# A change to a kernel

A Trainium2 kernel in raw Bass. Each change is traced through the code before it is run; then its result is given, and at the end why.

## The inputs

The reference program's inputs, by name, type and shape:

~~~text
x: float32 [4, 512, 512]
ctx_1024: float32 [4, 512, 256]
g_xattn: float32 [2]
g_ffn: float32 [2]
L0_xattn_in_proj_w: float32 [512, 256]
L0_xattn_conv_w: float32 [512, 1, 4]
L0_xattn_conv_b: float32 [512]
L0_xattn_x_proj_w: float32 [48, 512]
L0_xattn_dt_proj_w: float32 [512, 16]
L0_xattn_dt_proj_b: float32 [512]
L0_xattn_A_log: float32 [512, 16]
L0_xattn_D: float32 [512]
L0_ffn_w1: float32 [2048, 512]
L0_ffn_w2: float32 [512, 2048]
L1_xattn_Wq: float32 [128, 256]
L1_xattn_bq: float32 [128]
L1_xattn_Wk: float32 [128, 256]
L1_xattn_bk: float32 [128]
L1_ffn_proj1: float32 [2048, 512]
L1_ffn_proj1_bias: float32 [2048]
L1_ffn_proj2: float32 [512, 2048]
L1_ffn_proj2_bias: float32 [512]
L1_ffn_gate_w: float32 [512, 8]
~~~

## The kernel

This version passes the check below. Parts that the changes do not touch are left out, as marked.

~~~python
from contextlib import ExitStack
import numpy as np
import concourse.bass as bass
from concourse import mybir
F32 = mybir.dt.float32
BF16 = mybir.dt.bfloat16
ALU = mybir.AluOpType
ACT = mybir.ActivationFunctionType
AX = mybir.AxisListType
P = 128
B = 4
L = 512
D = 512
C = 256
FF = 2048
NS = 16
R = 16
TAPS = 4
T = L // P
J = D // P
KC = C // P
FT = FF // P
FC = FF // 512
HALF = 2
W = HALF * L
HN = NS * (J // HALF)
SCANBUFS = 3
DECAYBUFS = 3
RING = 4
PAD = TAPS - 1
LN_EPS = 1e-5
Q_EPS = 1e-5
MAGIC = 1.5 * 2.0 ** 23
# ... lines 34 to 46 stand in the diff
        self.sem, self.per, self.n = sem, per, 0
    def start(self):
        assert self.n in (0, self.per), (self.n, self.per)
        self.n = 0
    def link(self, eng, b, ins):
        self.n += 1
        ins.then_inc(self.sem, 1)
        eng.wait_ge(self.sem, b * self.per + self.n)
def program(nc, x_d, ctxT_d, ipw_d, xpw_d, dtw_d, pch_d, w1_d, w2_d, wqk_d, bqk_d, ffn_d, b1_d, b2_d, gate_d,
            ident_d, identb_d, pick_d, out_d):
    with ExitStack() as ctx:
        def sb(name, shape, dt=F32):
            return ctx.enter_context(nc.sbuf_tensor(name, shape, dt))
        def sem(name):
            return ctx.enter_context(nc.semaphore(name))
        banks = [ctx.enter_context(nc.psum_tensor(f"bank{i}", [P, 512], F32)) for i in range(8)]
        ident = sb("ident", [P, P])
# ... lines 64 to 69 left out
        dtw = sb("dtw", [R, D])
        pch = sb("pch", [P, J, PC_N])
# ... lines 72 to 76 left out
        gates = sb("gates", [P, 4])
# ... lines 78 to 80 left out
        wstat = sb("wstat", [P, 2, 4])
        ring = sb("ring", [P, RING, 2 * D])
        ctxT = sb("ctxT", [P, KC, L])
        xres = sb("xres", [P, T, D])
        xpad = sb("xpad", [P, 2, PAD + L])
        u = sb("u", [P, J, L])
        dt = sb("dt", [P, J, L])
        du = sb("du", [P, J, L])
        decay = sb("decay", [P, DECAYBUFS, HALF, L])
        work = sb("work", [P, SCANBUFS, HALF, L])
        bcast = sb("bcast", [P, 2, L])
# ... lines 92 to 98 stand in the diff
        qT = sb("qT", [P, J, L], BF16)
        zst = sb("zst", [P, J, 12])
        x1n = ccast[:, 0, :]
        q1 = sb("q1", [P, D], BF16)
        mst = sb("mst", [P, T, 16])
# ... lines 104 to 108 left out
        hq = sb("hq", [P, FF], BF16)
# ... lines 110 to 115 stand in the diff
        s_stage = sem("s_stage")
# ... lines 117 to 133 left out
        s_inprojc = sem("s_inprojc")
        s_conv = sem("s_conv")
        s_u = sem("s_u")
        s_xdbl = sem("s_xdbl")
        s_xd = sem("s_xd")
        s_split = sem("s_split")
        s_dtmm = sem("s_dtmm")
# ... lines 141 to 146 stand in the diff
        s_du = sem("s_du")
        s_accin = sem("s_accin")
# ... lines 149 to 151 left out
        s_dbu = sem("s_dbu")
        s_dbuP = sem("s_dbuP")
        s_scan = sem("s_scan")
        s_hc = sem("s_hc")
        s_acc = sem("s_acc")
        s_qkmm = sem("s_qkmm")
        s_qk = sem("s_qk")
        s_emm = sem("s_emm")
# ... lines 160 to 166 left out
        s_zs = sem("s_zs")
        s_y = sem("s_y")
        s_yT = sem("s_yT")
        s_x1 = sem("s_x1")
        s_x1st = sem("s_x1st")
        s_x1rs = sem("s_x1rs")
        s_q1 = sem("s_q1")
        s_q1T = sem("s_q1T")
        s_qT = sem("s_qT")
        s_mm1 = sem("s_mm1")
        s_gelu = sem("s_gelu")
# ... lines 178 to 193 left out
        s_fmm1 = sem("s_fmm1")
# ... lines 195 to 205 stand in the diff
        consts = (
            (ipw[:], ipw_d.rearrange("(k p) e -> p k e", p=P)),
            (pch[:], pch_d.rearrange("(j p) c -> p j c", p=P)),
# ... lines 209 to 216 left out
        def carry_wait(eng, name):
            eng.sem_inc(carried[name], 1)
# ... lines 219 to 255 left out
        def _(pe):
# ... lines 257 to 263 stand in the diff
                          start=True, stop=True).then_inc(s_bc, 1)
            def bcast_next(b, slot, which, i):
                if slot in SCAN_SLOTS and which < len(SCAN_SLOTS[slot]) and SCAN_SLOTS[slot][which] + 1 < NS:
# ... lines 267 to 272 left out
            def prep(b, prev, part):
                if part in (0, 1):
# ... lines 275 to 278 left out
                    for j in (2 * part, 2 * part + 1):
# ... lines 280 to 283 left out
                        for k in range(KC):
                            last = pe.matmul(banks[j % 2][:], ipw[:, k, j * P:(j + 1) * P], ctxT[:, k, :],
                                             start=k == 0, stop=k == KC - 1)
                        last.then_inc(s_inproj, 1)
                if part == 2:
                    pe.wait_ge(s_u, b + 1)
# ... lines 290 to 308 stand in the diff
                    last = pe.matmul(banks[1][:], wqk[:, k, i, :], ctxT[:, k, :], start=k == 0, stop=k == KC - 1)
                last.then_inc(s_qkmm, 1)
            def energies(b, j):
# ... lines 312 to 315 left out
                pe.matmul(banks[1][:], qk[:, 0, j * P:(j + 1) * P], qk[:, 1, :],
                          start=True, stop=True).then_inc(s_emm, 1)
# ... lines 318 to 329 stand in the diff
                    pe.wait_ge(s_q1, b * T + t + 1)
# ... lines 331 to 337 stand in the diff
            def up1(b, t):
                pe.wait_ge(s_qT, b * T + t + 1)
                for c in range(FC):
# ... lines 341 to 386 left out
            def attend(b, t):
                pe.wait_ge(s_xnTc, b * 2 * T + t + 1)
                if t == 0:
                    pe.wait_ge(s_gelu, b * T * FC + T * FC)
                    pe.wait_ge(s_att, b * J + J)
                if t == T - 1:
                    pe.wait_ge(s_x2, b * T + T)
                for k in range(J):
                    last = pe.matmul(banks[4 + t][:], xnT[:, k, t * P:(t + 1) * P], attT[:, k, :],
                                     start=k == 0, stop=k == J - 1)
                last.then_inc(s_xm, 1)
# ... lines 398 to 407 left out
            def f_down(b, f):
                if f < 0:
                    return
                pe.wait_ge(s_fgelu, b * FT + f + 1)
                if f == 0:
                    pe.wait_ge(s_x3, b * T + T)
                for t in range(T):
                    last = pe.matmul(banks[4 + t][:], hT[:, f % 4, t * P:(t + 1) * P], ring[:, f % RING, D:2 * D],
                                     start=f == 0, stop=f == FT - 1)
                last.then_inc(s_fmm2, 1)
            def pass_(b, scans, rest=True):
# ... lines 419 to 434 stand in the diff
                        if slot == ATT_LAST_SLOT:
# ... lines 436 to 438 left out
                    if rest:
                        if 1 <= slot <= T:
# ... lines 441 to 460 stand in the diff
                        if slot == QK_SLOT:
# ... lines 462 to 493 stand in the diff
                pe.matmul(banks[3][:, i:i + 1], ones[:], wsum[:, i:i + 1], start=True, stop=True).then_inc(s_wmean, 1)
# ... lines 495 to 502 left out
        def _(act):
# ... lines 504 to 513 left out
            def copy_next(b, slot, which, i):
                if slot in SCAN_SLOTS and which < len(SCAN_SLOTS[slot]) and SCAN_SLOTS[slot][which] + 1 < NS:
                    copy_bc(b, SCAN_SLOTS[slot][which] + 1, i)
            def decay_half(b, s):
                if s >= DECAYBUFS:
# ... lines 519 to 525 stand in the diff
                last.then_inc(s_decay, 1)
# ... lines 527 to 534 left out
            def prep(b, prev, part):
                if part in (0, 1):
                    for j in (2 * part, 2 * part + 1):
# ... lines 538 to 578 stand in the diff
                if prev is not None:
                    act.wait_ge(s_xm, prev * T + T)
                act.activation(attT[:, :, j * P:(j + 1) * P], banks[1][:].rearrange("p (k m) -> p k m", k=J),
                               ACT.Copy).then_inc(s_att, 1)
            def qk_copy(b, prev, i):
                act.wait_ge(s_qkmm, b * 2 + i + 1)
                act.activation(qk[:, i, :], banks[1][:], ACT.Identity, bias=bqk[:, i:i + 1]).then_inc(s_qk, 1)
            def energy_exp(b, j):
                act.wait_ge(s_emax, b * J + j + 1)
                if j:
# ... lines 589 to 609 stand in the diff
            def gelu1(b, t):
                for c in range(FC):
                    g = t * FC + c
                    act.wait_ge(s_mm1, b * T * FC + g + 1)
# ... lines 614 to 617 left out
            def norm_copy(b, i):
                act.wait_ge(s_xnT, b * 2 * T + i + 1)
                t = i % T
                if i >= T:
                    act.wait_ge(s_xm, b * T + t + 1)
                bank = 3 if i < T else 2 + i % 2
                act.activation(xnT[:, :, t * P:(t + 1) * P], banks[bank][:].rearrange("p (k l) -> p k l", k=J),
                               ACT.Copy).then_inc(s_xnTc, 1)
# ... lines 626 to 631 left out
            def f_gelu(b, f):
# ... lines 633 to 635 left out
                act.activation(hT[:, f % 4, :], banks[2 + f % 2][:], ACT.Gelu, bias=b1[:, f:f + 1]).then_inc(s_fgelu, 1)
# ... lines 637 to 652 stand in the diff
                        if slot == ATT_LAST_SLOT:
# ... lines 654 to 656 left out
                            qk_copy(m, prev, 0)
# ... lines 658 to 672 stand in the diff
                        if slot == QK_SLOT:
# ... lines 674 to 704 stand in the diff
            act.wait_ge(s_aneg, 1)
            act.activation(a_neg[:], a_neg[:], ACT.Copy, scale=-1.0).then_inc(s_aneg, 1)
# ... lines 707 to 712 left out
            def quantise(i, c):
                dst = (w1q if i == 0 else w2q)[:].rearrange("p a b -> p (a b)")
                act.wait_ge(s_wscaled, 4 * i + c + 1)
                act.activation(dst[:, c * FF:(c + 1) * FF], stage[:, c * FF:(c + 1) * FF], ACT.Copy,
                               bias=-MAGIC).then_inc(s_wq, 1)
# ... lines 718 to 722 left out
        def _(dve):
            def half_step(b, n, p):
# ... lines 725 to 742 left out
                dve.tensor_tensor(w3, w3, ccast[:, n % 2, :].unsqueeze(1).broadcast_to([P, HALF, L]),
                                  ALU.mult).then_inc(s_hc, 1)
            def prep(b, prev, part):
                if part == 0:
                    dve_p.start()
# ... lines 748 to 762 stand in the diff
                if part == 2:
# ... lines 764 to 790 stand in the diff
            def energy_max(b, slot):
                if slot in ATT_SLOTS:
                    j = ATT_SLOTS[slot]
                    dve.wait_ge(s_emm, b * J + j + 1)
                    dve.tensor_reduce(ast[:, j, 0:1], banks[1][:], AX.X, ALU.max, negate=True).then_inc(s_emax, 1)
            def mixer_last(b, prev, slot):
                if slot == ZSTAT_SLOT:
                    dve.wait_ge(s_x, b * 16 + 16)
                    for j in range(J):
                        dve_m.link(dve, b, dve.bn_stats(zst[:, j, 0:6], xres[:, j, :]))
                        carry_wait(dve, "dve")
                        dve.bn_aggr(zst[:, j, 6:8], zst[:, j, 0:6]).then_inc(s_zst, 1)
# ... lines 803 to 840 stand in the diff
                dve_m.link(dve, b, dve.reciprocal(ast[:, j, 2:3], ast[:, j, 1:2]))
                dve.tensor_scalar(ex[:], ex[:], ast[:, j, 2:3], None, ALU.mult).then_inc(s_eprob, 1)
            def norm(b, i):
                t = i % T
                st = fst[:, t, 8:18]
                dve_f.link(dve, b, dve.bn_stats(st[:, 0:6], xb[:, t, :]))
                carry_wait(dve, "dve")
                dve.bn_aggr(st[:, 6:8], st[:, 0:6]).then_inc(s_lnst, 1)
            def norm_apply(b, i):
                t = i % T
                st = fst[:, t, 8:18]
                dve.wait_ge(s_lnrs, b * 2 * T + i + 1)
                if i >= 2:
                    dve.wait_ge(s_xnT, b * 2 * T + i - 1)
                dve.tensor_scalar(xn[:, i % 2, :], xb[:, t, :], st[:, 6:7], st[:, 9:10],
                                  ALU.subtract, ALU.mult).then_inc(s_xn, 1)
# ... lines 857 to 883 left out
            def third(b, t):
                dve.wait_ge(s_xm, b * T + t + 1)
                dve.scalar_tensor_tensor(xb[:, t, :], banks[4 + t][:], gates[:, 1:2], xb[:, t, :],
                                         ALU.mult, ALU.add).then_inc(s_x3, 1)
                dve.wait_ge(s_x3, b * T + t + 1)
                norm(b, T + t)
# ... lines 890 to 903 left out
            def weight_scale(i, c):
                w = stage[:, c * FF:(c + 1) * FF]
                dve.wait_ge(s_wstat, i + 1)
                dve_w.link(dve, 0, dve.tensor_scalar(w, w, wstat[:, i, 1:2], 1.0, ALU.mult, ALU.min))
                dve.tensor_scalar(w, w, -1.0, MAGIC, ALU.max, ALU.add).then_inc(s_wscaled, 1)
            def weight_mean(i):
                dve.wait_ge(s_wmean, i + 1)
# ... lines 911 to 925 stand in the diff
                    dve_f.start()
# ... lines 927 to 941 stand in the diff
                            h_quant(b, slot)
                            if slot:
# ... lines 944 to 960 stand in the diff
                        if 1 <= slot < T:
                            norm_apply(b, slot - 1)
                        if slot < T:
# ... lines 964 to 973 stand in the diff
                        half(m, slot, 1, 1)
# ... lines 975 to 980 stand in the diff
            pass_(B - 1, False)
# ... lines 982 to 1003 stand in the diff
                carry_wait(pool, "pool")
                tally.link(pool, b, pool.tensor_scalar(tmp, var, eps, 1.0, ALU.add, ALU.mult))
                ins = pool.tensor_tensor(out, tmp, expo[:, 0:1], ALU.pow)
# ... lines 1007 to 1025 left out
            def half(b, slot, which, p):
                if slot in SCAN_SLOTS and which < len(SCAN_SLOTS[slot]):
                    n = SCAN_SLOTS[slot][which]
                    accumulate(b, n, p)
                    if p == 0 and n + 1 < NS:
                        state_input(b, n + 1)
# ... lines 1032 to 1045 left out
            def norm(b, i):
                st = fst[:, i % T, 8:18]
                pool.wait_ge(s_lnst, b * 2 * T + i + 1)
                rsqrt(pool_f, b, st[:, 8:9], st[:, 7:8], LN_EPS, st[:, 9:10], s_lnrs)
# ... lines 1050 to 1053 left out
            def bias(b, t):
                pool.wait_ge(s_xn, b * 2 * T + T + t + 1)
                if t == 0:
                    pool.wait_ge(s_b2, 1)
                pool.tensor_tensor(xb[:, t, :], xb[:, t, :], b2[:], ALU.add).then_inc(s_x3b, 1)
# ... lines 1059 to 1064 left out
            def weight_rms(i):
# ... lines 1066 to 1073 left out
                else:
                    pool.wait_ge(s_gates, 1)
                    carry_wait(pool, "pool")
# ... lines 1077 to 1085 stand in the diff
                if rest:
                    pool_f.start()
                if scans:
                    pool_m.start()
                for slot in range(SLOTS):
                    if rest:
                        if slot < T:
# ... lines 1093 to 1123 stand in the diff
                        half(m, slot, 1, 1)
# ... lines 1125 to 1137 left out
    xp = np.asarray(L0_xattn_x_proj_w)
    rank, rest = xp[:R].T, xp[R:].T
# ... lines 1140 to 1143 left out
    part = np.arange(P)[:, None]
# ... lines 1145 to 1174 left out
~~~

## The check

Each version is built for the chip and then run in the instruction-level simulator with its race detector on. The run must end, and the outputs must be finite and agree with the reference within bounds. A version can fail by a data race, a semaphore race, a deadlock, NaN or inf, wrong values, a read of memory that it has not written, or a refusal by the build. The simulator fills memory that was never written with NaN and refuses most reads of bytes that still belong to an earlier tile.

## Change 1, to the kernel above

~~~diff
--- before.py
+++ after.py
@@ -34,13 +34,15 @@
 SLOTS = 15
 PC_CONVW, PC_CONVB, PC_DTB, PC_D, PC_ALOG = 0, TAPS, TAPS + 1, TAPS + 2, TAPS + 3
 PC_N = TAPS + 3 + NS
-SCAN_SLOTS = {4: (0,), 5: (1,), 6: (2, 3), 7: (4, 5), 8: (6, 7), 9: (8, 9), 10: (10, 11), 11: (12, 13), 12: (14, 15)}
+SCAN_SLOTS = {4: (0,), 5: (1, 2), 6: (3, 4), 7: (5, 6), 8: (7, 8), 9: (9, 10), 10: (11, 12), 11: (13, 14), 12: (15,)}
 QK_SLOT = 6
 ATT_SLOTS = {7: 0, 8: 1, 9: 2, 10: 3}
 ATT_LAST_SLOT = 11
-ZSTAT_SLOT = 12
+ZSTAT_SLOT = 11
+ZS_SLOT = 12
 GATE_SLOT = 13
 QUANT_SLOT = 14
+DT_BANKS = (0, 1, 5, 6)
 FFN_SLOTS = {6 + i: (2 * i, 2 * i + 1) for i in range(FT // 2)}
 class Tally:
     def __init__(self, sem, per):
@@ -92,7 +94,7 @@
         ccast = sb("ccast", [P, 2, L])
         xd = sb("xd", [P, L])
         xd3 = sb("xd3", [P, L], BF16)
-        zs = bcast
+        sptmp = (work[:, 2, :, :], ccast[:])
         attT = sb("attT", [P, J, D])
         qk = xpad[:, :, PAD:]
         ex = xd
@@ -110,6 +112,7 @@
         hqT = sb("hqT", [P, FT, P], BF16)
         xn = sb("xn", [P, 2, D])
         hT = sb("hT", [P, 4, L])
+        zs = (xn, qk)
         fst = sb("fst", [P, T, 24])
         bf_bank = [banks[i][:, :].bitcast(BF16) for i in range(8)]
         s_const = sem("s_const")
@@ -141,6 +144,7 @@
         s_spabs = sem("s_spabs")
         s_spmax = sem("s_spmax")
         s_spexp = sem("s_spexp")
+        s_sptmp = sem("s_sptmp")
         s_spln = sem("s_spln")
         s_log = sem("s_log")
         s_dt = sem("s_dt")
@@ -195,11 +199,10 @@
         s_fgelu = sem("s_fgelu")
         s_fmm2 = sem("s_fmm2")
         s_x4 = sem("s_x4")
-        dve_p = Tally(sem("dve_p"), 3 * J + 4 + J)
+        dve_p = Tally(sem("dve_p"), 2 * J + 4 + 2)
         dve_m = Tally(sem("dve_m"), J + J + 8 * T)
         dve_f = Tally(sem("dve_f"), 6 * T)
         pool_s = Tally(sem("pool_s"), 0)
-        pool_p = Tally(sem("pool_p"), J)
         pool_m = Tally(sem("pool_m"), 2 * J + T)
         pool_f = Tally(sem("pool_f"), 2 * T)
         dve_w = Tally(sem("dve_w"), 0)
@@ -257,7 +260,7 @@
             def scan_bcast(b, n, i):
                 if n == 0 and i == 0:
                     pe.wait_ge(s_split, b + 1)
-                    pe.wait_ge(s_spmax, b * J + J - 1)
+                    pe.wait_ge(s_spmax, b * J + J)
                 else:
                     pe.wait_ge(s_bcc, b * 2 * NS + 2 * n + i)
                 pe.matmul(banks[0][:], pick[:, i * NS + n:i * NS + n + 1].broadcast_to([P, P]), xd3[:],
@@ -290,19 +293,14 @@
                     for j in range(J):
                         last = pe.matmul(banks[0][:], xpw[:, j, :], u[:, j, :], start=j == 0, stop=j == J - 1)
                     last.then_inc(s_xdbl, 1)
-                if part in (3, 4):
-                    if part == 3:
-                        pe.wait_ge(s_xd, b + 1)
-                    for j in (2 * (part - 3), 2 * (part - 3) + 1):
-                        if j >= 2:
-                            pe.wait_ge(s_spmax, b * J + j - 1)
-                        pe.matmul(banks[j % 2][:], dtw[:, j * P:(j + 1) * P], xd[0:R, :],
+                if part == 3:
+                    pe.wait_ge(s_xd, b + 1)
+                    if prev is not None:
+                        pe.wait_ge(s_gelu, prev * T * FC + T * FC)
+                    for j in range(J):
+                        pe.matmul(banks[DT_BANKS[j]][:], dtw[:, j * P:(j + 1) * P], xd[0:R, :],
                                   start=True, stop=True).then_inc(s_dtmm, 1)
-                if part == 4:
-                    scan_bcast(b, 0, 0)
-                    scan_bcast(b, 0, 1)
             def qk_products(b, prev, i):
-                pe.wait_ge(s_spmax, b * J + J)
                 if i:
                     pe.wait_ge(s_qk, b * 2 + 1)
                 for k in range(KC):
@@ -318,12 +316,12 @@
             def gate_transposes(b):
                 for t in range(T):
                     if t == 0:
-                        pe.wait_ge(s_y, b * J + J)
+                        pe.wait_ge(s_y, b * 2 + 2)
                         pe.wait_ge(s_att, b * J + J)
                     if t >= 2:
                         pe.wait_ge(s_x1, b * T + t - 1)
                     for j in range(J):
-                        last = pe.transpose(banks[t % 2][:, j * P:(j + 1) * P], u[:, j, t * P:(t + 1) * P], ident[:])
+                        last = pe.transpose(banks[(t + 1) % 2][:, j * P:(j + 1) * P], u[:, j, t * P:(t + 1) * P], ident[:])
                     last.then_inc(s_yT, 1)
             def q_transposes(b, ts):
                 for t in ts:
@@ -331,7 +329,7 @@
                     if t:
                         pe.wait_ge(s_qT, b * T + t)
                     else:
-                        pe.wait_ge(s_x1, b * T + T)
+                        pe.wait_ge(s_x1, b * T + T - 1)
                     for k in range(J):
                         last = pe.transpose(bf_bank[1][:, k * P:(k + 1) * P], q1[:, k * P:(k + 1) * P], identb[:])
                     last.then_inc(s_q1T, 1)
@@ -419,16 +417,25 @@
                 m, prev = (b + 1, b) if rest else (0, None)
                 for slot in range(SLOTS):
                     f0, f1 = FFN_SLOTS.get(slot, (FT, FT + 1))
+                    if scans and slot == 2:
+                        prep(m, prev, 2)
                     if rest:
                         if slot == 0:
                             up1(b, 0)
+                            q_transposes(b, (1,))
                         if 2 <= slot <= 4:
                             norm_transpose(b, slot - 2)
+                        if slot == 5:
+                            norm_transpose(b, 5)
                         if slot + 1 < T:
                             up1(b, slot + 1)
+                        if slot == 0:
+                            q_transposes(b, (2, 3))
                     if scans:
                         if slot in (0, 1, 3):
                             prep(m, prev, slot)
+                        if slot == 4:
+                            scan_bcast(m, 0, 1)
                         bcast_next(m, slot, 0, 0)
                         if slot in ATT_SLOTS and ATT_SLOTS[slot]:
                             att_transpose(m, ATT_SLOTS[slot] - 1)
@@ -441,20 +448,20 @@
                             down1(b, slot - 1)
                         if slot < T:
                             transpose_h(b, slot)
+                        if slot == 3:
+                            attend(b, 0)
                         if slot == 4:
-                            attend(b, 0)
-                        if slot == 5:
+                            attend(b, 1)
                             attend(b, 2)
-                            norm_transpose(b, 4)
+                            norm_transpose(b, 3)
+                            attend(b, 3)
                         if slot in FFN_SLOTS:
                             f_up(b, f0)
                     else:
                         weights(slot)
                     if scans:
-                        if slot == 2:
-                            prep(m, prev, 2)
                         if slot == 3:
-                            prep(m, prev, 4)
+                            scan_bcast(m, 0, 0)
                         bcast_next(m, slot, 0, 1)
                         if slot in ATT_SLOTS:
                             energies(m, ATT_SLOTS[slot])
@@ -462,32 +469,30 @@
                             qk_products(m, prev, 1)
                     if rest:
                         if slot == 4:
-                            attend(b, 1)
-                            norm_transpose(b, 3)
+                            norm_transpose(b, 4)
                         if slot == 5:
-                            attend(b, 3)
-                            for i in range(T + 1, 2 * T):
-                                norm_transpose(b, i)
+                            norm_transpose(b, 6)
                         if slot in FFN_SLOTS:
                             f_up(b, f1)
                     if scans:
                         bcast_next(m, slot, 1, 0)
+                    if rest and slot >= 6:
+                        f_down(b, f0 - 2)
+                    if scans:
                         if slot == GATE_SLOT:
                             gate_transposes(m)
-                    if rest and slot >= 6:
-                        f_down(b, f0 - 2)
-                    if scans:
                         bcast_next(m, slot, 1, 1)
                         if slot == QUANT_SLOT:
-                            q_transposes(m, (0, 1))
-                    if rest and slot >= 6:
-                        f_down(b, f1 - 2)
-                    if scans and slot == QUANT_SLOT:
-                        q_transposes(m, (2, 3))
+                            q_transposes(m, (0,))
+                    if rest:
+                        if slot == 5:
+                            norm_transpose(b, 7)
+                        if slot >= 6:
+                            f_down(b, f1 - 2)
             def weights(slot):
-                if slot == 2:
+                if slot == 4:
                     weight_mean(0)
-                if slot == 7:
+                if slot == 9:
                     weight_mean(1)
             def weight_mean(i):
                 pe.wait_ge(s_wsq, i + 1)
@@ -519,7 +524,7 @@
                     act.wait_ge(s_scan, b * HN + s - DECAYBUFS + 1)
                 n, p = divmod(s, 2)
                 if n == 0:
-                    act.wait_ge(s_dt, b * J + (p + 1) * HALF)
+                    act.wait_ge(s_dt, b * 2 + p + 1)
                 for q in range(HALF):
                     last = act.activation(decay[:, s % DECAYBUFS, q, 1:], dt[:, p * HALF + q, 1:], ACT.Exp,
                                           scale=a_neg[:, p * HALF + q, n:n + 1])
@@ -538,41 +543,40 @@
                         act.wait_ge(s_inproj, b * J + j + 1)
                         if j >= 2:
                             act.wait_ge(s_conv, b * J + j - 1)
-                        elif prev is not None:
-                            act.wait_ge(s_conv, prev * J + J)
-                        act.activation(xpad[:, j % 2, PAD:], banks[j % 2][:], ACT.Copy).then_inc(s_inprojc, 1)
+                        elif prev is not None and j == 0:
+                            act.wait_ge(s_y, prev * 2 + 2)
+                            act.wait_ge(s_yT, prev * T + T)
+                        act.activation(xpad[:, j % 2, PAD:], banks[j % 2][:], ACT.Copy)
+                        act.activation(u[:, j, :], banks[j % 2][:], ACT.Identity, scale=pch[:, j, TAPS - 1:TAPS],
+                                       bias=pch[:, j, PC_CONVB:PC_CONVB + 1]).then_inc(s_inprojc, 1)
                 if part == 2:
                     act.wait_ge(s_conv, b * J + J)
                     act.activation(u[:], u[:], ACT.Silu).then_inc(s_u, 1)
                 if part == 5:
                     act.wait_ge(s_xdbl, b + 1)
                     act.activation(xd[:], banks[0][:], ACT.Copy).then_inc(s_xd, 1)
-                if part in (3, 4):
-                    js = (2 * (part - 3), 2 * (part - 3) + 1)
-                    for j in js:
-                        tmp = work[:, j % 2, :, :]
+                if part == 3:
+                    if prev is not None:
+                        act.wait_ge(s_acc, prev * HN + HN)
+                    for j in range(J):
                         act.wait_ge(s_dtmm, b * J + j + 1)
-                        if j >= 2:
-                            act.wait_ge(s_dt, b * J + j - 1)
-                        elif prev is not None:
-                            act.wait_ge(s_acc, prev * HN + HN)
-                        act.activation(tmp[:, 0, :], banks[j % 2][:], ACT.Abs,
+                        act.activation(du[:, j, :], banks[DT_BANKS[j]][:], ACT.Abs,
                                        bias=pch[:, j, PC_DTB:PC_DTB + 1]).then_inc(s_spabs, 1)
-                    for j in js:
-                        tmp = work[:, j % 2, :, :]
-                        act.wait_ge(s_spabs, b * J + j + 1)
-                        act.activation(tmp[:, 0, :], tmp[:, 0, :], ACT.Exp, scale=-1.0).then_inc(s_spexp, 1)
-                    for j in js:
-                        tmp = work[:, j % 2, :, :]
-                        act.wait_ge(s_spexp, b * J + j + 1)
-                        act.activation(tmp[:, 1, :], tmp[:, 0, :], ACT.Ln, bias=1.0).then_inc(s_spln, 1)
-                if part == 4:
+                    for p in range(2):
+                        js = slice(p * HALF, (p + 1) * HALF)
+                        act.wait_ge(s_spabs, b * J + (p + 1) * HALF)
+                        act.activation(work[:, p, :, :], du[:, js, :], ACT.Exp, scale=-1.0).then_inc(s_spexp, 1)
+                    for p in range(2):
+                        js = slice(p * HALF, (p + 1) * HALF)
+                        act.wait_ge(s_spexp, b * 2 + p + 1)
+                        act.activation(du[:, js, :], work[:, p, :, :], ACT.Ln, bias=1.0).then_inc(s_spln, 1)
+                if part == 6:
                     if prev is not None:
-                        act.wait_ge(s_y, prev * J + J)
+                        act.wait_ge(s_dbu, prev * NS + NS)
+                        act.wait_ge(s_dbuP, prev * NS + NS)
                     copy_bc(b, 0, 0)
-                    act.wait_ge(s_split, b + 1)
-                    if prev is not None:
-                        act.wait_ge(s_q1, prev * T + T)
+                if part == 7:
+                    act.wait_ge(s_dt, b * 2 + 2)
                     copy_bc(b, 0, 1)
             def att_copy(b, prev, j):
                 act.wait_ge(s_eT, b * J + j + 1)
@@ -589,21 +593,15 @@
                     act.wait_ge(s_eT, b * J + j)
                 act.activation(ex[:], banks[1][:], ACT.Exp, bias=ast[:, j, 0:1],
                                accum_out=ast[:, j, 1:2]).then_inc(s_eexp, 1)
-            def gates_silu(b, prev):
+            def gates_silu(b):
+                act.wait_ge(s_emm, b * J + J)
                 for j in range(J):
                     act.wait_ge(s_zrs, b * J + j + 1)
-                    if j >= 2:
-                        act.wait_ge(s_y, b * J + j - 1)
-                    elif j == 0:
-                        act.wait_ge(s_dbu, b * NS + NS)
-                        act.wait_ge(s_dbuP, b * NS + NS)
-                    act.activation(zs[:, j % 2, :], xres[:, j, :], ACT.Silu, scale=zst[:, j, 9:10],
+                    act.activation(zs[j // HALF][:, j % HALF, :], xres[:, j, :], ACT.Silu, scale=zst[:, j, 9:10],
                                    bias=zst[:, j, 10:11]).then_inc(s_zs, 1)
-            def q_copy(b, prev, ts):
+            def q_copy(b, ts):
                 for t in ts:
                     act.wait_ge(s_q1T, b * T + t + 1)
-                    if prev is not None and t == 0:
-                        act.wait_ge(s_mm1, prev * T * FC + T * FC)
                     act.activation(qT[:, :, t * P:(t + 1) * P],
                                    bf_bank[1][:, 0:J * P].rearrange("p (k l) -> p k l", k=J),
                                    ACT.Copy).then_inc(s_qT, 1)
@@ -637,16 +635,27 @@
             def pass_(b, scans, rest=True):
                 m, prev = (b + 1, b) if rest else (0, None)
                 for slot in range(SLOTS):
+                    if scans and slot == 2:
+                        prep(m, prev, 2)
                     if rest:
                         if slot == 0:
                             gelu1(b, 0)
+                            q_copy(b, (1,))
                         if 2 <= slot <= 4:
                             norm_copy(b, slot - 2)
+                        if slot == 5:
+                            norm_copy(b, 5)
                         if slot + 1 < T:
                             gelu1(b, slot + 1)
-                    if scans:
-                        if slot < T:
+                        if slot == 0:
+                            q_copy(b, (2, 3))
+                    if scans:
+                        if slot == 2:
+                            prep(m, prev, 5)
+                        if slot in (0, 1, 3):
                             prep(m, prev, slot)
+                        if slot == 4:
+                            prep(m, prev, 7)
                         copy_next(m, slot, 0, 0)
                         if slot in ATT_SLOTS and ATT_SLOTS[slot]:
                             att_copy(m, prev, ATT_SLOTS[slot] - 1)
@@ -658,15 +667,13 @@
                     if rest:
                         if slot < T:
                             h_copy(b, slot)
-                        if slot == 5:
-                            norm_copy(b, 4)
+                        if slot == 4:
+                            norm_copy(b, 3)
                     else:
                         weights(slot)
                     if scans:
-                        if slot == 2:
-                            prep(m, prev, 5)
                         if slot == 3:
-                            prep(m, prev, 4)
+                            prep(m, prev, 6)
                         copy_next(m, slot, 0, 1)
                         if slot in ATT_SLOTS:
                             energy_exp(m, ATT_SLOTS[slot])
@@ -674,31 +681,32 @@
                             qk_copy(m, prev, 1)
                     if rest:
                         if slot == 4:
-                            norm_copy(b, 3)
+                            norm_copy(b, 4)
                         if slot == 5:
-                            for i in range(T + 1, 2 * T):
-                                norm_copy(b, i)
+                            norm_copy(b, 6)
                         if slot in FFN_SLOTS:
                             for f in FFN_SLOTS[slot]:
                                 f_gelu(b, f)
                     if scans:
                         copy_next(m, slot, 1, 0)
                         decays(m, slot, 1)
-                        if slot == GATE_SLOT:
-                            gates_silu(m, prev)
+                        if slot == ZS_SLOT:
+                            gates_silu(m)
                         copy_next(m, slot, 1, 1)
                         if slot == QUANT_SLOT:
-                            q_copy(m, prev, range(T))
+                            q_copy(m, (0,))
+                    if rest and slot == 5:
+                        norm_copy(b, 7)
             def weights(slot):
-                if slot == 2:
+                if slot == 4:
                     square(0, w1q[:].rearrange("p a b -> p (a b)"))
-                if 4 <= slot < 6:
-                    quantise(0, 2 * (slot - 4))
-                    quantise(0, 2 * (slot - 4) + 1)
-                if slot == 7:
+                if 5 <= slot < 7:
+                    quantise(0, 2 * (slot - 5))
+                    quantise(0, 2 * (slot - 5) + 1)
+                if slot == 9:
                     square(1, w2q[:].rearrange("p a b -> p (a b)"))
-                if 8 <= slot < 12:
-                    quantise(1, slot - 8)
+                if 10 <= slot < 14:
+                    quantise(1, slot - 10)
             act.wait_ge(s_const, const_wait)
             act.activation(gates[:], gates[:], ACT.Tanh).then_inc(s_gates, 1)
             act.activation(a_neg[:], pch[:, :, PC_ALOG:], ACT.Exp).then_inc(s_aneg, 1)
@@ -748,15 +756,10 @@
                 if part in (0, 1):
                     for j in (2 * part, 2 * part + 1):
                         dve.wait_ge(s_inprojc, b * J + j + 1)
-                        if prev is not None and j == 0:
-                            dve.wait_ge(s_yT, prev * T + T)
-                        xp = xpad[:, j % 2, :]
-                        dve_p.link(dve, b, dve.tensor_scalar(u[:, j, :], xp[:, 0:L], pch[:, j, 0:1],
-                                                             pch[:, j, PC_CONVB:PC_CONVB + 1], ALU.mult, ALU.add))
-                        for k in range(1, TAPS):
-                            ins = dve.scalar_tensor_tensor(u[:, j, :], xp[:, k:k + L], pch[:, j, k:k + 1], u[:, j, :],
-                                                           ALU.mult, ALU.add)
-                            if k < TAPS - 1:
+                        for k in range(TAPS - 1):
+                            ins = dve.scalar_tensor_tensor(u[:, j, :], xpad[:, j % 2, k:k + L], pch[:, j, k:k + 1],
+                                                           u[:, j, :], ALU.mult, ALU.add)
+                            if k < TAPS - 2:
                                 dve_p.link(dve, b, ins)
                             else:
                                 ins.then_inc(s_conv, 1)
@@ -764,27 +767,30 @@
                     dve.wait_ge(s_xd, b + 1)
                     if prev is not None:
                         dve.wait_ge(s_bc, prev * 2 * NS + 2 * NS)
-                        dve.wait_ge(s_q1, prev * T + T)
                     tmp = x1n
                     dve_p.link(dve, b, dve.tensor_copy(xd3[:], xd[:]))
                     dve_p.link(dve, b, dve.tensor_tensor(tmp, xd[:], xd3[:], ALU.subtract))
                     dve_p.link(dve, b, dve.tensor_copy(xd3[64:128, :], tmp[64:128, :]))
                     dve_p.link(dve, b, dve.tensor_tensor(tmp[96:128, :], tmp[96:128, :], xd3[96:128, :], ALU.subtract))
                     dve.tensor_copy(xd3[96:128, :], tmp[96:128, :]).then_inc(s_split, 1)
-                if part in (3, 4):
-                    js = (2 * (part - 3), 2 * (part - 3) + 1)
-                    for j in js:
+                if part == 3:
+                    for j in range(J):
                         dve.wait_ge(s_spabs, b * J + j + 1)
-                        dve.tensor_scalar(dt[:, j, :], banks[j % 2][:], pch[:, j, PC_DTB:PC_DTB + 1], 0.0,
+                        dve.tensor_scalar(dt[:, j, :], banks[DT_BANKS[j]][:], pch[:, j, PC_DTB:PC_DTB + 1], 0.0,
                                           ALU.add, ALU.max).then_inc(s_spmax, 1)
-                    for j in js:
-                        tmp, ln = work[:, 2, j % 2, :], work[:, j % 2, 1, :]
-                        dve.wait_ge(s_log, b * J + j + 1)
-                        dve.wait_ge(s_spln, b * J + j + 1)
-                        dve_p.link(dve, b, dve.tensor_tensor(tmp, tmp, ln, ALU.add))
-                        dve.tensor_tensor(dt[:, j, :], dt[:, j, :], tmp, ALU.add).then_inc(s_dt, 1)
-                        dve.wait_ge(s_dt, b * J + j + 1)
-                        dve.tensor_tensor(du[:, j, :], dt[:, j, :], u[:, j, :], ALU.mult).then_inc(s_du, 1)
+                if part == 4:
+                    for p in range(2):
+                        dve.wait_ge(s_spexp, b * 2 + p + 1)
+                        dve.tensor_scalar(sptmp[p], work[:, p, :, :], 1.0, -1.0, ALU.add, ALU.add).then_inc(s_sptmp, 1)
+                if part == 5:
+                    for p in range(2):
+                        js = slice(p * HALF, (p + 1) * HALF)
+                        dve.wait_ge(s_log, b * 2 + p + 1)
+                        dve.wait_ge(s_spln, b * 2 + p + 1)
+                        dve_p.link(dve, b, dve.tensor_tensor(sptmp[p], sptmp[p], du[:, js, :], ALU.add))
+                        dve.tensor_tensor(dt[:, js, :], dt[:, js, :], sptmp[p], ALU.add).then_inc(s_dt, 1)
+                        dve.wait_ge(s_dt, b * 2 + p + 1)
+                        dve.tensor_tensor(du[:, js, :], dt[:, js, :], u[:, js, :], ALU.mult).then_inc(s_du, 1)
             def half(b, slot, which, p):
                 if slot in SCAN_SLOTS and which < len(SCAN_SLOTS[slot]):
                     half_step(b, SCAN_SLOTS[slot][which], p)
@@ -803,38 +809,41 @@
                 if slot in ATT_SLOTS:
                     att_probs(b, slot)
                 if slot == GATE_SLOT:
-                    for j in range(J):
-                        dve.wait_ge(s_zs, b * J + j + 1)
-                        if j % HALF == 0:
-                            dve.wait_ge(s_acc, b * HN + HN - 1 + j // HALF)
-                        dve.tensor_tensor(u[:, j, :], u[:, j, :], zs[:, j % 2, :], ALU.mult).then_inc(s_y, 1)
+                    for p in range(2):
+                        js = slice(p * HALF, (p + 1) * HALF)
+                        dve.wait_ge(s_zs, b * J + (p + 1) * HALF)
+                        dve.wait_ge(s_acc, b * HN + HN - 1 + p)
+                        dve.tensor_tensor(u[:, js, :], u[:, js, :], zs[p][:, :, :], ALU.mult).then_inc(s_y, 1)
                     for t in range(T):
-                        dve.wait_ge(s_yT, b * T + t + 1)
-                        dve.scalar_tensor_tensor(xres[:, t, :], banks[t % 2][:], gates[:, 0:1], xres[:, t, :],
-                                                 ALU.mult, ALU.add).then_inc(s_x1, 1)
-                        dve.wait_ge(s_x1, b * T + t + 1)
-                        dve_m.link(dve, b, dve.bn_stats(mst[:, t, 0:6], xres[:, t, :]))
-                        carry_wait(dve, "dve")
-                        dve.bn_aggr(mst[:, t, 6:8], mst[:, t, 0:6]).then_inc(s_x1st, 1)
+                        first_sum(b, t)
+                        if t == T - 2:
+                            quantise(b, 0)
                 if slot == QUANT_SLOT:
-                    for t in range(T):
-                        st = mst[:, t, :]
-                        dve.wait_ge(s_x1rs, b * T + t + 1)
-                        if t:
-                            dve.wait_ge(s_q1, b * T + t)
-                        dve_m.link(dve, b, dve.tensor_scalar(x1n, xres[:, t, :], st[:, 6:7], st[:, 9:10],
-                                                             ALU.subtract, ALU.mult))
-                        dve_m.link(dve, b, dve.tensor_reduce(st[:, 10:11], x1n, AX.X, ALU.max,
-                                                             apply_absolute_value=True))
-                        dve_m.link(dve, b, dve.tensor_scalar(st[:, 11:12], st[:, 10:11], Q_EPS, None, ALU.max))
-                        dve_m.link(dve, b, dve.reciprocal(st[:, 12:13], st[:, 11:12]))
-                        dve_m.link(dve, b, dve.tensor_scalar(st[:, 12:13], st[:, 12:13], 127.0, None, ALU.mult))
-                        dve_m.link(dve, b, dve.tensor_scalar(st[:, 13:14], st[:, 11:12], wstat[:, 0, 3:4], None,
-                                                             ALU.mult))
-                        dve_m.link(dve, b, dve.tensor_scalar(x1n, x1n, st[:, 12:13], MAGIC, ALU.mult, ALU.add))
-                        if t:
-                            dve.wait_ge(s_q1T, b * T + t)
-                        dve.tensor_scalar(q1[:], x1n, MAGIC, 127.0, ALU.subtract, ALU.min).then_inc(s_q1, 1)
+                    quantise(b, 1)
+            def first_sum(b, t):
+                dve.wait_ge(s_yT, b * T + t + 1)
+                dve.scalar_tensor_tensor(xres[:, t, :], banks[(t + 1) % 2][:], gates[:, 0:1], xres[:, t, :],
+                                         ALU.mult, ALU.add).then_inc(s_x1, 1)
+                dve.wait_ge(s_x1, b * T + t + 1)
+                dve_m.link(dve, b, dve.bn_stats(mst[:, t, 0:6], xres[:, t, :]))
+                carry_wait(dve, "dve")
+                dve.bn_aggr(mst[:, t, 6:8], mst[:, t, 0:6]).then_inc(s_x1st, 1)
+            def quantise(b, t):
+                st = mst[:, t, :]
+                dve.wait_ge(s_x1rs, b * T + t + 1)
+                if t:
+                    dve.wait_ge(s_q1, b * T + t)
+                dve_m.link(dve, b, dve.tensor_scalar(x1n, xres[:, t, :], st[:, 6:7], st[:, 9:10],
+                                                     ALU.subtract, ALU.mult))
+                dve_m.link(dve, b, dve.tensor_reduce(st[:, 10:11], x1n, AX.X, ALU.max, apply_absolute_value=True))
+                dve_m.link(dve, b, dve.tensor_scalar(st[:, 11:12], st[:, 10:11], Q_EPS, None, ALU.max))
+                dve_m.link(dve, b, dve.reciprocal(st[:, 12:13], st[:, 11:12]))
+                dve_m.link(dve, b, dve.tensor_scalar(st[:, 12:13], st[:, 12:13], 127.0, None, ALU.mult))
+                dve_m.link(dve, b, dve.tensor_scalar(st[:, 13:14], st[:, 11:12], wstat[:, 0, 3:4], None, ALU.mult))
+                dve_m.link(dve, b, dve.tensor_scalar(x1n, x1n, st[:, 12:13], MAGIC, ALU.mult, ALU.add))
+                if t:
+                    dve.wait_ge(s_q1T, b * T + t)
+                dve.tensor_scalar(q1[:], x1n, MAGIC, 127.0, ALU.subtract, ALU.min).then_inc(s_q1, 1)
             def att_probs(b, slot):
                 j = ATT_SLOTS[slot]
                 dve.wait_ge(s_eexp, b * J + j + 1)
@@ -911,15 +920,15 @@
                 dve.tensor_scalar(wstat[:, i, 0:1], banks[3][:, i:i + 1], 1.0 / (FF * D), Q_EPS,
                                   ALU.mult, ALU.max).then_inc(s_wms, 1)
             def weights(slot):
-                if slot == 2:
+                if slot == 4:
                     weight_mean(0)
-                if slot == 3:
-                    for c in range(4):
-                        weight_scale(0, c)
-                if slot == 7:
+                if 5 <= slot < 7:
+                    weight_scale(0, 2 * (slot - 5))
+                    weight_scale(0, 2 * (slot - 5) + 1)
+                if slot == 9:
                     weight_mean(1)
-                if 8 <= slot < 12:
-                    weight_scale(1, slot - 8)
+                if 10 <= slot < 14:
+                    weight_scale(1, slot - 10)
             def pass_(b, scans, rest=True):
                 m, prev = (b + 1, b) if rest else (0, None)
                 if rest:
@@ -927,15 +936,20 @@
                 if scans:
                     dve_m.start()
                 for slot in range(SLOTS):
+                    if scans and slot == 3:
+                        prep(m, prev, 3)
                     if rest:
                         if slot < T:
                             h_scale(b, slot)
                         if slot == 4:
                             second(b, 3)
+                            third(b, 0)
+                        if slot == 5:
+                            norm_apply(b, 5)
+                            third(b, 3)
                     if scans:
                         if slot == 3:
-                            prep(m, prev, 2)
-                            prep(m, prev, 3)
+                            prep(m, prev, 4)
                         half(m, slot, 0, 0)
                     if rest:
                         if slot < T:
@@ -944,17 +958,16 @@
                                 second(b, slot - 1)
                         if slot == 4:
                             norm_apply(b, 3)
-                            third(b, 0)
+                            third(b, 1)
                         if slot == 5:
-                            norm_apply(b, 5)
-                            third(b, 2)
+                            norm_apply(b, 6)
                     else:
                         weights(slot)
                     if scans:
-                        if slot < 2:
+                        if slot < 3:
                             prep(m, prev, slot)
                         if slot == 3:
-                            prep(m, prev, 4)
+                            prep(m, prev, 5)
                         half(m, slot, 0, 1)
                         energy_max(m, slot)
                     if rest:
@@ -964,10 +977,8 @@
                             h_copy(b, slot)
                         if slot == 4:
                             norm_apply(b, 4)
-                            third(b, 1)
+                            third(b, 2)
                         if slot == 5:
-                            norm_apply(b, 6)
-                            third(b, 3)
                             norm_apply(b, 7)
                     if scans:
                         half(m, slot, 1, 0)
@@ -975,6 +986,9 @@
                         mixer_last(m, prev, slot)
                     if rest and slot == SLOTS - 1:
                         fourth(b)
+                    if scans and slot == QUANT_SLOT:
+                        quantise(m, 2)
+                        quantise(m, 3)
             pass_(None, True, rest=False)
             with dve.Fori(0, B - 1) as i:
                 pass_(i, True)
@@ -982,22 +996,17 @@
         @block.gpsimd
         def _(pool):
             def prep(b, part):
-                if part == 3:
-                    pool_p.start()
-                for j in (2 * (part - 3), 2 * (part - 3) + 1):
-                    e, tmp = work[:, j % 2, 0, :], work[:, 2, j % 2, :]
-                    pool.wait_ge(s_spexp, b * J + j + 1)
-                    if j >= 2:
-                        pool.wait_ge(s_dt, b * J + j - 1)
-                    carry_wait(pool, "pool")
-                    pool_p.link(pool, b, pool.tensor_scalar(tmp, e, 1.0, -1.0, ALU.add, ALU.add))
-                    pool.tensor_tensor(tmp, e, tmp, ALU.subtract).then_inc(s_log, 1)
-                for j in (2 * (part - 3), 2 * (part - 3) + 1):
-                    pool.wait_ge(s_du, b * J + j + 1)
-                    carry_wait(pool, "pool")
-                    pool.tensor_scalar(u[:, j, :], u[:, j, :], pch[:, j, PC_D:PC_D + 1], 1.0,
-                                       ALU.mult, ALU.mult).then_inc(s_accin, 1)
                 if part == 4:
+                    for p in range(2):
+                        pool.wait_ge(s_sptmp, b * 2 + p + 1)
+                        pool.tensor_tensor(sptmp[p], work[:, p, :, :], sptmp[p], ALU.subtract).then_inc(s_log, 1)
+                if part == 5:
+                    for j in range(J):
+                        if j % HALF == 0:
+                            pool.wait_ge(s_du, b * 2 + j // HALF + 1)
+                        carry_wait(pool, "pool")
+                        pool.tensor_scalar(u[:, j, :], u[:, j, :], pch[:, j, PC_D:PC_D + 1], 1.0,
+                                           ALU.mult, ALU.mult).then_inc(s_accin, 1)
                     pool.wait_ge(s_accin, b * J + J)
                     state_input(b, 0)
             def rsqrt(tally, b, tmp, var, eps, out, last=None):
@@ -1077,9 +1086,9 @@
                     pool.tensor_scalar(st[:, 3:4], st[:, 2:3], 1.0 / 127.0, gates[:, 2:3], ALU.mult, ALU.mult)\
                         .then_inc(s_wstat, 1)
             def weights(slot):
-                if slot == 2:
+                if slot == 4:
                     weight_rms(0)
-                if slot == 7:
+                if slot == 9:
                     weight_rms(1)
             def pass_(b, scans, rest=True):
                 m = b + 1 if rest else 0
@@ -1093,31 +1102,32 @@
                             h_round(b, slot)
                         if slot == 4:
                             norm(b, 3)
+                            norm(b, 4)
+                        if slot == 5:
+                            norm(b, 7)
+                            bias(b, 1)
                     else:
                         weights(slot)
                     if scans:
                         if slot == 3:
-                            prep(m, 3)
+                            prep(m, 4)
                         half(m, slot, 0, 0)
                     if rest:
                         if 1 <= slot < T:
                             norm(b, slot - 1)
                         if slot == 4:
-                            norm(b, 4)
-                        if slot == 5:
-                            bias(b, 1)
-                            norm(b, 6)
-                    if scans:
-                        if slot == 3:
-                            prep(m, 4)
-                        half(m, slot, 0, 1)
-                    if rest:
-                        if slot == 4:
-                            bias(b, 0)
                             norm(b, 5)
                         if slot == 5:
                             bias(b, 2)
-                            norm(b, 7)
+                    if scans:
+                        if slot == 3:
+                            prep(m, 5)
+                        half(m, slot, 0, 1)
+                    if rest:
+                        if slot == 4:
+                            norm(b, 6)
+                            bias(b, 0)
+                        if slot == 5:
                             bias(b, 3)
                     if scans:
                         half(m, slot, 1, 0)
~~~

### Trace

1. Diff inventory.
   - Constants: `SCAN_SLOTS` shifts, zstat moves to slot 11, `ZS_SLOT` 12 and `DT_BANKS` (0,1,5,6) are new.
   - Buffers: `zs` becomes `(xn, qk)` and `sptmp` is `work[:,2]` and `ccast`.
   - Semaphores: `s_sptmp` is added, the `dve_p` count changes and `pool_p` goes.
   - PE: all four dt matmuls in part 3, scan broadcasts split over slots 3 and 4, gate banks `(t+1)%2`, q transposes 1 to 3 in the next pass, attends earlier.
   - ACT: the last conv tap goes into `u`, softplus runs in halves through `du`, the silu moves to slot 12.
   - DVE: three conv taps, softplus parts 3 to 5, `first_sum`/`quantise` helpers, `third` earlier. Weight work moves to later slots.
   - Pool: parts 4 and 5, norms and biases reordered.

2. Do the tallies agree? `dve_p` per pass: conv links k=0,1 for four j give 8, the split gives 4, part 5 gives 2. The sum is 14, and 2*4+4+2 = 14. `dve_m` quantise still has 7 links plus one `bn_stats` per t, 8T. `pool_p` has no remaining user in the printed lines.

3. Conv. `u = pch[TAPS-1]*x + CONVB` is written by ACT, then DVE adds k=0,1,2 from `xpad[k:k+L]`. Column offset PAD=3 is tap 3, so the sum is the same. The increment sits on the second activation, behind the `xpad` one on the same strict FIFO engine; `decay` uses the same last-instruction increment. Reuse of `u` and `xpad` in the next pass is guarded at j=0 by `s_y >= prev*2+2` and `s_yT >= prev*T+T`. At j=2, `s_conv >= b*J+1` frees `xpad[0]`.

4. Are banks 5 and 6 free for dt? Part 3 waits `s_gelu >= prev*T*FC+T*FC`, so up-projection reads are over. The next printed writers are `attend(b,1)` and `attend(b,2)` in slot 4. In slot 3 PE ran `scan_bcast(m,0,0)`, which waits `s_spmax >= b*J+J`; each DVE max waited on its `s_spabs`, so both readers are done. `attend(b,0)` uses bank 4, outside the set. The banks of `down1` are left out; bank 7 is the one whose `attend` waits `s_x2`. ACT and DVE do not meet in one bank, since DVE waits `s_spabs` for that j.

5. Softplus data flow. `du` gets the abs value after `s_acc >= prev*HN+HN`, which follows the scans and so the old state inputs. Exp writes `work[:,p]` after `s_spabs` 2 and 4. Ln overwrites `du` only after `s_spexp` p+1, whose instruction read it. DVE writes `sptmp[p]` from e, Pool subtracts after `s_sptmp`, and DVE adds after `s_log` and `s_spln`. Then dt, `s_dt` and `du = dt*u` follow. Values: max(x,0)+ln(1+e)+(e-((1+e)-1)), as before. Counts are 2 per batch, and `decay_half` waits `b*2+p+1`, consistent.

6. `ccast` is now `sptmp[1]`. Does ACT overwrite it early? `prep(m,prev,7)` waits `s_dt >= b*2+2`, incremented by the add that reads `sptmp[1]`. Before it, the split's last DVE instruction reads `tmp[96:128]` in `ccast[:,0]` with `s_split`, and part 4 writes `ccast` on DVE without waiting `s_split`. This is write after read on one engine. The Trainium skill warns of same-engine read-after-write and describes DVE as in-order with a flush; four `s_spmax` instructions stand between. In `quantise` the wait on `s_q1` before rewriting `x1n` orders the same kind of pair, so a strict detector could object here. This remains a doubt, not a finding.

7. The removed `s_q1` wait in part 2: the split writes `x1n` after quantise 3 read it. DVE waits `s_xd`; that follows PE work issued after `q_transposes(b,(2,3))`, which waited `s_q1` T. It is covered.

8. Gate values. ACT writes `zs[0]=xn` at slot 12. Its `norm_copy(b,7)` in slot 5 waited all 2T `s_xnT`, so PE has read `xn`. `zs[1]=qk` is guarded by `s_emm >= b*J+J`. DVE reads both in slot 13 after `s_zs` 2 and 4. Next `xn` writes follow `s_y` through `s_yT`. The pad columns of `xpad` lie outside `qk`.

9. Gate banks: t=0,1,2,3 go to 1,0,1,0. `q_transposes` t=0 writes bank 1 after `s_x1 >= T-1` = 3, covering t=2. Bank 0 of t=3 is read by `first_sum(3)`; PE's next printed write of bank 0 follows `q_transposes(b,(1,))`, whose `s_q1` 2 comes after `first_sum(3)` on DVE. The start of `prep` parts 0 and 1, where bank 1 must await `s_qT`, is left out.

10. Could the split quantise deadlock? DVE at slot 14: quantise 1 waits `s_q1T` 1, given by PE slot 14. Then `fourth(b)`, then quantise 2 waits `s_q1T` 2. PE enters the next pass, `up1(b,0)` needs `s_qT` 1 from ACT slot 14, and transposes t=1. Quantise 3 needs `s_q1T` 3, after `up1(b,1)`, which needs `s_qT` 2 from `q_copy(b,(1,))`; ACT reaches that after `gelu1(b,0)`. The t=2 transpose needs `s_q1` 3 from quantise 2 and `s_qT` 2. If `gelu1(b,1)` needed a buffer freed by DVE's `h_scale(b,0)` and `up1(b,1)` needed that gelu, a cycle would form; those lines are left out. The pass issues `gelu1(slot+1)` ahead of work on tile `slot`, which fits double buffering.

11. Slot 4 and 5 order. PE: attend 1, attend 2, transpose 3, attend 3, transpose 4. DVE: second 3, third 0, half, apply 3, third 1, half, apply 4, third 2; slot 5: apply 5, third 3, half, apply 6, half, apply 7. Pool: norm 3, 4, half, 5, half, 6, bias 0; slot 5: norm 7, bias 1, half, bias 2. Third 1 needs `s_xm` 2; attend 1 needs `s_xnTc` 2, done. Apply 5 needs `s_lnrs` 6 from Pool norm 5, after third 1, and `s_xnT` 4, after apply 3. Norm 7 needs third 3, which needs attend 3 and thus norm_copy 3. Bias 2 needs apply 6, whose norm 6 is already issued. No cycle appears.

12. Scan: slot 4 has n=0, slot 5 has 1,2, slot 12 has 15. `bcast_next` yields n=1 at slot 4, 2 and 3 at slot 5, and at slot 12 the guard `15+1 < NS` stops it. `scan_bcast(m,0,1)` at slot 4 waits `s_bcc` +1, given by ACT part 6 in slot 3. `copy_bc(b,0,0)` waits `s_dbu` and `s_dbuP`, the old readers of `bcast`.

13. Weights: mean at 4 and 9, scale and quantise at 5 to 6 and 10 to 13 on both engines, in matching chunk order. `wstat[:,0,3]` is written by Pool in slot 4, before slot 13. Operands stay legal: Pool touches SBUF alone, and each DVE op takes at most one PSUM tensor.

14. Weighing: nothing printed ends in a certain fault. The first fault to fear is a race on `ccast` between split and part 4, then a hidden wait left behind by the moved q transposes. The riskiest new access is the dt matmul into banks 5 and 6, closed by `pe.wait_ge(s_spmax, b * J + J)` before `attend(b, 1)`. The forecast is a pass.

Verdict before the run: it passes the check (chance of passing: 70 in 100).

### Result

The version failed with a data race.

~~~text
RaceCondition: Single-core race (core 0)
WRITE(ccast) without proper synchronization with prior op READ(ccast) which is DVE instruction #21, but this WRITE is only synchronized with DVE instructions through #20.
Prior Instruction I-2876 : DVE TensorCopy wait:S[dve_p]>=12 out=[dt.bfloat16@xd3_set+49152:[[512, 32], [1, 512]]] in=[dt.float32@ccast_set+98304:[[1024, 32], [1, 512]]]  update:S[s_split]++1
Current Instruction I-2888 : DVE TensorScalarPtr wait:S[s_spexp]>=2 out=[dt.float32@ccast_set:[[1024, 128], [1, 1024]]] in=[dt.float32@work_set+1024:[[3072, 128], [1, 1024]], 1, -1] op0=AluOpType.add reverse0=False op1=AluOpType.add reverse1=False apply_transpose=False is_tensor_scalar_addr=False is_scalar_tensor_tensor=False is_tensor_tensor_scan=False negate_second_output=False  update:S[s_sptmp]++1
~~~

## Trying a fix

Step 6 raised this pair: DVE #21, the split's last `tensor_copy`, reads `ccast`, while I-2888, part 4's write of `sptmp[1]`, is ordered only through #20. A repair can make DVE wait for this batch's `s_split` before part 4 writes; other printed `ccast` rewrites are already ordered.

~~~diff
--- before.py
+++ after.py
@@ -780,4 +780,5 @@
                                           ALU.add, ALU.max).then_inc(s_spmax, 1)
                 if part == 4:
+                    dve.wait_ge(s_split, b + 1)
                     for p in range(2):
                         dve.wait_ge(s_spexp, b * 2 + p + 1)
~~~

The wait counts #21 itself, so the `ccast` read is finished before either `sptmp` write. `s_split` rises once per batch, and part 2 in slot 2 precedes part 4 in slot 3 on DVE, so no deadlock or tally change follows; the next increment is also behind the wait on DVE. The remaining risk is a second fault hidden by this one, perhaps in the moved q transposes or the bank reuse resting on left-out lines. Chance of passing: 77 in 100.

The patched version passed the check.

The run confirms the wait before part 4 as a repair under this check; the patched version was not run on a chip. It cures the fault with a real completion order. "before part 4 writes" is wider than needed: `sptmp = (work[:, 2, :, :], ccast[:])` puts only the p=1 trip on `ccast`, so the p=0 write needs no wait for the split. By the printed code the same wait just before the p=1 write would do.

## Why change 1 failed

The rule, from the message, is that DVE program order alone does not order a write after an earlier read: a wait has to reach the read's own increment or that of a later DVE compute instruction, or an explicit drain has to stand between them. The message counts DVE instructions "through #20", one short of the read.

In the passing kernel the softplus scratch lay in `work`, and ACT's copy into `ccast` stood behind `act.wait_ge(s_split, b + 1)`.

On a chip likely only the checker objects (not run): the Trainium skill's PSUM page calls VectorE's queue strict FIFO, and five DVE instructions stand between the read and the write. The same-engine hazard measured on its VectorE page is a read after a write, removed by one intervening op.

The trace in hindsight. Step 6 reached the exact pair, "part 4 writes `ccast` on DVE without waiting `s_split`", then left it as "a doubt, not a finding". It leaned on in-order issue and a flush. The printed code argued otherwise: `quantise` has `dve.wait_ge(s_q1, b * T + t)` before `x1n` is rewritten, the same read-then-write pair on DVE. Step 6 quoted that parallel and did not act on it. Following `s_spexp` back through `s_spabs` and `s_dtmm` to `s_xd` would have shown that it never passes through `s_split`.

Step 6 also counted four instructions between; the p=0 `tensor_scalar` makes five. Step 14 ranked this race first to fear and still forecast a pass. Its second fear, a wait hidden among the moved q transposes, named no fault, and the patched version leaves those lines unchanged. Step 7's closure for the removed `s_q1` wait holds, since `s_xd` comes after PE's transposes of `q1`.

To carry over. When scratch in raw Bass moves onto a buffer that the same engine read earlier, name the semaphore incremented by that last read and find a wait before the new write that reaches it, or reaches the increment of a later compute instruction on that engine, or find an explicit drain between the two; engine order did not satisfy this checker.
